# Moving the high-half casts of the split convolution operands for phase 2 and half of phase 3 from the Vector engine to GpSimd

A Trainium2 kernel in raw Bass, reviewed for correctness before it was run.

## The reference

~~~python
import numpy as np
import jax
import jax.numpy as jnp
def _softmax(x, axis=-1):
    return jax.nn.softmax(x, axis=axis)
def _gelu(x):
    return jax.nn.gelu(x, approximate=True)
def _silu(x):
    return jax.nn.silu(x)
def _sigmoid(x):
    return jax.nn.sigmoid(x)
def _layernorm(x, axis=-1, eps=1e-05):
    m = jnp.mean(x, axis=axis, keepdims=True)
    v = jnp.var(x, axis=axis, keepdims=True)
    return (x - m) / jnp.sqrt(v + eps)
def _scatter_add(tgt, idx, src, axis=0):
    return tgt.at[idx].add(src)
def _segment_sum(src, seg, n):
    return jax.ops.segment_sum(src, seg, n)
kernel_name = 'mk_conv_preact_d2_conv_nchw64_r2_4a0ae2'
def setup_inputs(seed: int=0):
    np.random.seed(seed)
    _w = jnp.asarray
    def _rec_inputs():
        import jax
        import jax.numpy as jnp
        _gk = jax.random.key(seed)
        x = 8.816e-06 + 1 * jax.random.normal(jax.random.fold_in(_gk, 1), (16, 32, 112, 112), jnp.float32)
        return x
    x = _rec_inputs()
    def _L0_conv_setup():
        import jax, jax.numpy as jnp
        import numpy as np
        def _dct2_matrix(n: int) -> jnp.ndarray:
            k = np.arange(n)[:, None].astype(np.float64)
            m = np.arange(n)[None, :].astype(np.float64)
            d = np.cos(np.pi * (2.0 * m + 1.0) * k / (2.0 * n))
            scale = np.full((n, 1), np.sqrt(2.0 / n))
            scale[0, 0] = np.sqrt(1.0 / n)
            return jnp.asarray((scale * d).astype(np.float32))
        key = jax.random.key(seed)
        x = jax.random.normal(key, (32, 32, 112, 112), dtype=jnp.float32)
        return {'x': x}
    _L0_conv_all = _L0_conv_setup()
    _L0_conv_in = {k: v for k, v in _L0_conv_all.items() if k in ()}
    del _L0_conv_all
    def _L1_conv_setup():
        import jax, jax.numpy as jnp
        import numpy as np
        B, C, H, W = (64, 32, 32, 32)
        GROUPS = 32
        EPS = 1e-05
        NUM_STEPS = 6
        T0, T1 = (0.0, 1.0)
        def _group_norm(x, w, b):
            bb, cc, hh, ww = x.shape
            xr = x.reshape(bb, GROUPS, cc // GROUPS, hh, ww)
            mu = xr.mean(axis=(2, 3, 4), keepdims=True)
            var = xr.var(axis=(2, 3, 4), keepdims=True)
            xn = (xr - mu) * jax.lax.rsqrt(var + EPS)
            xn = xn.reshape(bb, cc, hh, ww)
            return xn * w[None, :, None, None] + b[None, :, None, None]
        def _concat_conv(t, x, w, b):
            tt = jnp.full((x.shape[0], 1, x.shape[2], x.shape[3]), t, x.dtype)
            xt = jnp.concatenate([tt, x], axis=1)
            y = jax.lax.conv_general_dilated(xt, w, window_strides=(1, 1), padding=((1, 1), (1, 1)), dimension_numbers=('NCHW', 'OIHW', 'NCHW'))
            return y + b[None, :, None, None]
        key = jax.random.key(seed)
        k0, k1, k2 = jax.random.split(key, 3)
        fan_in = (C + 1) * 3 * 3
        scale = 1.0 / np.sqrt(fan_in)
        return {'x': jax.random.normal(k0, (B, C, H, W), jnp.float32), 'gn1_w': jnp.ones((C,), jnp.float32), 'gn1_b': jnp.zeros((C,), jnp.float32), 'conv1_w': jax.random.normal(k1, (C, C + 1, 3, 3), jnp.float32) * scale, 'conv1_b': jnp.zeros((C,), jnp.float32), 'gn2_w': jnp.ones((C,), jnp.float32), 'gn2_b': jnp.zeros((C,), jnp.float32), 'conv2_w': jax.random.normal(k2, (C, C + 1, 3, 3), jnp.float32) * scale, 'conv2_b': jnp.zeros((C,), jnp.float32), 'gn3_w': jnp.ones((C,), jnp.float32), 'gn3_b': jnp.zeros((C,), jnp.float32)}
    _L1_conv_all = _L1_conv_setup()
    _L1_conv_in = {k: v for k, v in _L1_conv_all.items() if k in ('gn1_w', 'gn1_b', 'conv1_w', 'conv1_b', 'gn2_w', 'gn2_b', 'conv2_w', 'conv2_b', 'gn3_w', 'gn3_b')}
    del _L1_conv_all
    return {'x': x, 'L1_conv_gn1_w': _L1_conv_in['gn1_w'], 'L1_conv_gn1_b': _L1_conv_in['gn1_b'], 'L1_conv_conv1_w': _L1_conv_in['conv1_w'], 'L1_conv_conv1_b': _L1_conv_in['conv1_b'], 'L1_conv_gn2_w': _L1_conv_in['gn2_w'], 'L1_conv_gn2_b': _L1_conv_in['gn2_b'], 'L1_conv_conv2_w': _L1_conv_in['conv2_w'], 'L1_conv_conv2_b': _L1_conv_in['conv2_b'], 'L1_conv_gn3_w': _L1_conv_in['gn3_w'], 'L1_conv_gn3_b': _L1_conv_in['gn3_b']}
def reference(x, L1_conv_gn1_w, L1_conv_gn1_b, L1_conv_conv1_w, L1_conv_conv1_b, L1_conv_gn2_w, L1_conv_gn2_b, L1_conv_conv2_w, L1_conv_conv2_b, L1_conv_gn3_w, L1_conv_gn3_b):
    import jax
    import jax.numpy as jnp
    def _L0_conv_ref(x):
        import jax, jax.numpy as jnp
        import numpy as np
        def _dct2_matrix(n: int) -> jnp.ndarray:
            k = np.arange(n)[:, None].astype(np.float64)
            m = np.arange(n)[None, :].astype(np.float64)
            d = np.cos(np.pi * (2.0 * m + 1.0) * k / (2.0 * n))
            scale = np.full((n, 1), np.sqrt(2.0 / n))
            scale[0, 0] = np.sqrt(1.0 / n)
            return jnp.asarray((scale * d).astype(np.float32))
        B, C, H, W = x.shape
        Dh = _dct2_matrix(H)
        Dw = _dct2_matrix(W)
        y = jnp.einsum('kh,bchw->bckw', Dh, x)
        y = jnp.einsum('lw,bckw->bckl', Dw, y)
        return y
    def _L1_conv_ref(x, gn1_w, gn1_b, conv1_w, conv1_b, gn2_w, gn2_b, conv2_w, conv2_b, gn3_w, gn3_b):
        import jax, jax.numpy as jnp
        import numpy as np
        B, C, H, W = (64, 32, 32, 32)
        GROUPS = 32
        EPS = 1e-05
        NUM_STEPS = 6
        T0, T1 = (0.0, 1.0)
        def _group_norm(x, w, b):
            bb, cc, hh, ww = x.shape
            xr = x.reshape(bb, GROUPS, cc // GROUPS, hh, ww)
            mu = xr.mean(axis=(2, 3, 4), keepdims=True)
            var = xr.var(axis=(2, 3, 4), keepdims=True)
            xn = (xr - mu) * jax.lax.rsqrt(var + EPS)
            xn = xn.reshape(bb, cc, hh, ww)
            return xn * w[None, :, None, None] + b[None, :, None, None]
        def _concat_conv(t, x, w, b):
            tt = jnp.full((x.shape[0], 1, x.shape[2], x.shape[3]), t, x.dtype)
            xt = jnp.concatenate([tt, x], axis=1)
            y = jax.lax.conv_general_dilated(xt, w, window_strides=(1, 1), padding=((1, 1), (1, 1)), dimension_numbers=('NCHW', 'OIHW', 'NCHW'))
            return y + b[None, :, None, None]
        def odefunc(t, y):
            h = jax.nn.relu(_group_norm(y, gn1_w, gn1_b))
            h = _concat_conv(t, h, conv1_w, conv1_b)
            h = jax.nn.relu(_group_norm(h, gn2_w, gn2_b))
            h = _concat_conv(t, h, conv2_w, conv2_b)
            return _group_norm(h, gn3_w, gn3_b)
        dt = (T1 - T0) / NUM_STEPS
        def step(y, t):
            return (y + dt * odefunc(t, y), None)
        ts = T0 + dt * jnp.arange(NUM_STEPS, dtype=x.dtype)
        y1, _ = jax.lax.scan(step, x, ts)
        return y1
    def _gn(v, G=32, eps=1e-05):
        B_, C_, H_, W_ = v.shape
        g = v.reshape(B_, G, C_ // G, H_, W_)
        m = jnp.mean(g, axis=(2, 3, 4), keepdims=True)
        s = jnp.var(g, axis=(2, 3, 4), keepdims=True)
        return ((g - m) / jnp.sqrt(s + eps)).reshape(v.shape)
    def _ln_c(v, eps=1e-06):
        m = jnp.mean(v, axis=1, keepdims=True)
        s = jnp.var(v, axis=1, keepdims=True)
        return (v - m) / jnp.sqrt(s + eps)
    def _ln_t(v, eps=1e-05):
        m = jnp.mean(v, axis=-1, keepdims=True)
        s = jnp.var(v, axis=-1, keepdims=True)
        return (v - m) / jnp.sqrt(s + eps)
    def _to_tokens(v):
        B_, C_, H_, W_ = v.shape
        return v.reshape(B_, C_, H_ * W_).transpose(0, 2, 1)
    def _from_tokens(t, like):
        B_, C_, H_, W_ = like.shape
        return t.transpose(0, 2, 1).reshape(B_, C_, H_, W_)
    x = x + _L0_conv_ref(_gn(x))
    x = x + _L1_conv_ref(_gn(x), L1_conv_gn1_w, L1_conv_gn1_b, L1_conv_conv1_w, L1_conv_conv1_b, L1_conv_gn2_w, L1_conv_gn2_b, L1_conv_conv2_w, L1_conv_conv2_b, L1_conv_gn3_w, L1_conv_gn3_b)
    return x
_drawn_inputs = setup_inputs
def setup_inputs(seed=0):
    import zlib
    import numpy as np
    out = dict(_drawn_inputs(seed))
    spreads = {'L1_conv_gn1_w': (1.0, 0.2),
     'L1_conv_gn1_b': (0.0, 0.27),
     'L1_conv_conv1_b': (0.0, 0.8),
     'L1_conv_gn2_w': (1.0, 0.2),
     'L1_conv_gn2_b': (0.0, 0.276),
     'L1_conv_conv2_b': (0.0, 0.8),
     'L1_conv_gn3_w': (1.0, 0.2),
     'L1_conv_gn3_b': (0.0, 0.1)}
    factors = {}
    for name, (base, spread) in spreads.items():
        noise = np.random.default_rng([zlib.crc32(name.encode()), seed]).standard_normal(out[name].shape)
        drawn = base * np.exp(spread * noise) if base else spread * noise
        out[name] = jnp.asarray(drawn.astype(out[name].dtype))
    for name, factor in factors.items():
        out[name] = (out[name] * factor).astype(out[name].dtype)
    return out
~~~

## The kernel before

This version passed the check below.

Parts that the change does not touch are left out, as marked.

~~~python
from contextlib import ExitStack
import numpy as np
import concourse.bass as bass
from concourse import mybir
F32 = mybir.dt.float32
F16 = mybir.dt.float16
BF16 = mybir.dt.bfloat16
I32 = mybir.dt.int32
ALU = mybir.AluOpType
ACT = mybir.ActivationFunctionType
AX_X = mybir.AxisListType.X
RMAX = bass.bass_isa.ReduceOp.max
C = 32
H = 112
NA = H // 2
NB = NA + 1
P = NA + 1
HALF = NA // 2
AROWS = NA + 3
SLOTS = 2
STEPS = 6
DT = 1.0 / STEPS
EPS = 1e-5
R = 7
NP = 4
SEG = R * NA
BANK = 512
CQ = C // 2
NBATCH = CQ // 4
PIECE = CQ * H * H // 128
Z1, Z2, Y, IZ, IY, X0 = range(6)
MID, FOUR, FIVE, LAST_MID, LAST = range(5)
STATS = {
    MID: [(Z1, 0), (Z1, 1), (X0, 0), (Z2, 0), (Z2, 1)],
    FOUR: [(Z1, 0), (Z1, 1), (Z2, 0), (Z2, 1), (IZ, 0)],
    FIVE: [(Z1, 0), (IZ, 1), (Z1, 1), (IY, 0), (Z2, 0), (IY, 1), (Z2, 1)],
    LAST_MID: [(Z1, 0), (Z1, 1), (Z2, 0), (Z2, 1)],
    LAST: [(Z1, 0), (Z1, 1), (Z2, 0), (Z2, 1)],
}
POSTS = {
    MID: [(Z1, 0), (Z1, 1), (Z2, 0), (Y, 0), (Z2, 1), (Y, 1)],
    FOUR: [(Z1, 0), (Z1, 1), (Z2, 0), (Y, 0), (Z2, 1), (Y, 1), (IZ, 0)],
    FIVE: [(Z1, 0), (IZ, 1), (Z1, 1), (IY, 0), (Z2, 0), (IY, 1), (Z2, 1)],
    LAST_MID: [(Z1, 0), (Z1, 1), (Z2, 0), (Y, 0), (Z2, 1), (Y, 1)],
    LAST: [(Z1, 0), (Z1, 1), (Z2, 0), (Z2, 1)],
}
PRES = {MID: [(Z1, 0), (Z1, 1)],
        FOUR: [(Z1, 0), (Z1, 1), (IZ, 0)],
        FIVE: [(Z1, 0), (IZ, 1), (Z1, 1)],
        LAST_MID: [(Z1, 0), (Z1, 1)],
        LAST: [(Z1, 0), (Z1, 1)]}
NPOST = 4
NHALF_STEPS = 11
MEAN, E2, MS, ES, CYZ, VAR, VE, RSTD, SC, BI, T1, T2 = range(12)
NCOV = 4
HI_ACT, HI_DVE = 10, 6
G1, B1, G2, B2, G3, B3, CB1, CB2 = range(8)
LO_ROW = 32
PHASES = (("X", 0), ("X", 1), ("Y", 0), ("X", 2), ("Y", 1), ("X", 3), ("Y", 2), ("Y", 3))
PAIR_BANKS = ((0, 1, 2, 0), (1, 2, 0, 1), (2, 0, 1, 2), (2, 0, 1, 2))
PAIR_LAG = ((3, 3, 3, 3), (3, 3, 3, 3), (3, 3, 3, 3), (1, 4, 4, 3))
TOP, BOTTOM, COLUMN = 0, NA, 2 * NA
RIM = 2 * NA + R + 1
def dct_matrix():
    k = np.arange(H)[:, None].astype(np.float64)
    m = np.arange(H)[None, :].astype(np.float64)
    d = np.cos(np.pi * (2.0 * m + 1.0) * k / (2.0 * H))
    scale = np.full((H, 1), np.sqrt(2.0 / H))
    scale[0, 0] = np.sqrt(1.0 / H)
    return (scale * d).astype(np.float32)
def constants():
    d = dct_matrix()
    dct = np.stack([d.T, d.T.reshape(H, NA, 2).transpose(0, 2, 1).reshape(H, H)], axis=1)
    p = np.arange(128)
    same = (p[:, None] % C == p[None, :] % C).astype(np.float32)
    mats = np.zeros((128, 3, 128), np.float32)
    mats[:, 0] = same / 4
# ... lines 78 to 80 left out
    for conv in range(2):
        for q in range(4):
            rx, ry = q // 2, q % 2
            top, left = ry == (1, 0)[conv], rx == 0
            for ky in range(3):
                for kx in range(3):
                    row = [0.0] * 8
                    if top and ky == 0:
                        row[0] = -1.0
                        row[1] = float(left and kx == 0)
                        row[2] = float(not left and kx == 2)
                    if not top and ky == 2:
                        row[3] = -1.0
                        row[4] = float(left and kx == 0)
                        row[5] = float(not left and kx == 2)
                    row[6] = -float(left and kx == 0)
                    row[7] = -float(not left and kx == 2)
                    coef[3 * ky + kx, conv, q, 0:8] = row
                    coef[3 * ky + kx, conv, q, LO_ROW:LO_ROW + 8] = row
# ... lines 100 to 107 left out
def build(nc, x, wt, w0, par, dct_c, mats_c, coef_c, ind_c, x1d, yd, out):
    B = x.shape[0]
    GROUPS = B // SLOTS
    NHALF = 2 * B
    HALVES = 2 * SLOTS
    with ExitStack() as ctx:
        def sb(name, shape, dt=F32):
            return ctx.enter_context(nc.sbuf_tensor(name, shape, dt))
        def pb(name, banks=1):
            return ctx.enter_context(nc.psum_tensor(name, [128, banks * BANK], F32))
        def sem(name):
            return ctx.enter_context(nc.semaphore(name))
# ... lines 120 to 144 left out
        FIRST, SECOND = (xs[:], xn[:], x1s[:], bn0[:], m0[:]), (xsb, xnb, x1b, bn0b[:], m0b[:])
# ... lines 146 to 168 left out
        xps0 = cps[:, 3 * BANK:4 * BANK]
        setup_in = sem("setup_in")
        s_set = sem("s_set")
        s_max = sem("s_max")
        s_rimps = sem("s_rimps")
        set_done = sem("set_done")
        pool_set = sem("pool_set")
        pads_zero = sem("pads_zero")
        cross_done = sem("cross_done")
        pair_done = sem("pair_done")
        evac_done = sem("evac_done")
        row_done = sem("row_done")
        bn_done = sem("bn_done")
        pre_done = sem("pre_done")
        stat_done = sem("stat_done")
        stat_read = sem("stat_read")
        post_done = sem("post_done")
        pow_done = sem("pow_done")
        r_done = sem("r_done")
        hi_act = sem("hi_act")
        hi_dve = sem("hi_dve")
        cov_done = sem("cov_done")
        yz_done = sem("yz_done")
        lo_done = sem("lo_done")
        wrap_copied = sem("wrap_copied")
        seam_copied = sem("seam_copied")
        fix_done = sem("fix_done")
        sp_gate = sem("sp_gate")
        bias_set = sem("bias_set")
        dve_gate = sem("dve_gate")
        pool_gate = sem("pool_gate")
        pe_gate = sem("pe_gate")
        yup_done = sem("yup_done")
        sq_done = sem("sq_done")
        fin_done = sem("fin_done")
        y_out = [sem(f"y_out{s}") for s in range(SLOTS)]
        y_new = [sem(f"y_new{s}") for s in range(SLOTS)]
        xa_in = [sem(f"xa_in{s}") for s in range(SLOTS)]
        ibn_done = sem("ibn_done")
        y0_done = sem("y0_done")
        isq_done = sem("isq_done")
        shift_set = sem("shift_set")
        xs_in = sem("xs_in")
# ... lines 212 to 230 left out
        out_tail = sem("out_tail")
        def conv_at(g, s, phase):
            return 1 + 4 * (STEPS * g + s) + phase
        def events_before(table, first, g, s, kind):
            mid, four, five = (len(table[k]) for k in (MID, FOUR, FIVE))
# ... lines 236 to 271 left out
        def part(t, k):
            return t[:, 0:NA * NA].rearrange("p (n m) -> p n m", n=2)[:, :, k * SEG:(k + 1) * SEG]
        def part_rows(t, k):
            return part(t, k).rearrange("p n (i j) -> p n i j", j=NA)
        def ha_rows(slot, l, k):
            v = ha[slot][:, l, P + 1:P + 1 + (AROWS - 1) * P].rearrange("p (n i j) -> p n i j", n=2, j=P)
            return v[:, :, R * k:R * (k + 1), 0:NA]
        def hb_rows(slot, l, k):
            v = hb[slot][:, l, 1:1 + NA * P].rearrange("p (n i j) -> p n i j", n=2, j=P)
            return v[:, :, R * k:R * (k + 1), 0:NA]
# ... lines 282 to 285 left out
        def _(sp):
# ... lines 287 to 314 left out
            def last_piece(g, n):
                at = bass.ds((n + NHALF - HALVES) % NHALF, 1)
                sp.wait_ge(out_done, 16 * n + 16)
                sp.sem_inc(sp_gate, 1)
                sp.wait_ge(isq_done, SLOTS * (g + 1) + 1)
                sp.dma_start(fin[:, 0, :], x1_piece[at].rearrange("a p n -> (a p) n")).then_inc(fin_in, 16)
                sp.dma_start(fin[:, 1, :], y_piece[at].rearrange("a p n -> (a p) n")).then_inc(fin_in, 16)
                sp.wait_ge(add_done, n + 2)
                sp.dma_start(out_piece[at].rearrange("a p n -> (a p) n"),
                             fin[:, 2, :]).then_inc(out_done, 16)
            sp.sem_inc(out_done, 16 * (HALVES + 1))
            sp.sem_inc(fin_in, 32 * HALVES)
            sp.sem_inc(x1_out, 16)
            load_first(0, 0)
            load_first(0, 1)
# ... lines 330 to 348 left out
            LG = GROUPS - 1
            with sp.Fori(0, LG) as g:
# ... lines 351 to 358 left out
                for slot in range(SLOTS):
                    store_state(g, slot)
                    sp.wait_ge(y_out[slot], 128 * g + 128)
                    sp.sem_inc(sp_gate, 1)
                    new_state(slot, SLOTS * (g + 1) + slot + 1)
            with sp.Fori(0, HALVES) as s:
# ... lines 365 to 391 left out
            sp.wait_ge(x1_out, 16 * first_place(HALVES * GROUPS) + 16)
        @block.gpsimd
        def _(pool):
            def rsqrt(slot, kind, n):
                at = Y if kind == IY else kind
                pool.wait_ge(post_done, NPOST * n + 2)
                nc.gpsimd.tensor_tensor(col(small, slot, at, RSTD), col(small, slot, at, VE),
                                        half[:, 0:1], ALU.pow).then_inc(pow_done, 1)
            def wrap_rows(slot, c, wraps, pows):
# ... lines 401 to 403 left out
                pool.wait_ge(lo_done, NP * c + 1)
                pool.sem_inc(pool_gate, 1)
                nc.gpsimd.tensor_copy(row(0, NA), row(0, 0)).then_inc(wrap_copied, 1)
                pool.wait_ge(wrap_copied, 3 * wraps + 1)
                pool.sem_inc(pool_gate, 1)
                nc.gpsimd.tensor_copy(row(2, NA), row(2, 0)).then_inc(wrap_copied, 1)
                pool.wait_ge(wrap_copied, 3 * wraps + 2)
                pool.sem_inc(pool_gate, 1)
                nc.gpsimd.memset(row(0, 0), 0.0).then_inc(wrap_copied, 1)
                pool.wait_ge(wrap_copied, 3 * wraps + 3)
                pool.sem_inc(pool_gate, 1)
                nc.gpsimd.memset(row(2, 0), 0.0).then_inc(fix_done, 1)
                pool.wait_ge(fix_done, c + 1)
            def seam(slot, c, seams, pows):
                def row(p, idx):
                    return ha[slot][p * 64:(p + 1) * 64, :, idx * P + 1:idx * P + 1 + NA]
                pool.wait_ge(pow_done, pows)
                pool.wait_ge(lo_done, NP * c + 1)
                pool.sem_inc(pool_gate, 1)
                nc.gpsimd.tensor_copy(row(0, HALF + 1), row(1, HALF + 2)).then_inc(seam_copied, 1)
                pool.wait_ge(seam_copied, seams + 1)
                pool.sem_inc(pool_gate, 1)
                nc.gpsimd.tensor_copy(row(1, HALF + 1), row(0, HALF + 2)).then_inc(fix_done, 1)
                pool.wait_ge(fix_done, c + 1)
            def per_channel(v):
                return v.rearrange("p (c o) -> p c o", o=1).broadcast_to([H, CQ, H])
            def half_rsqrt(n, m):
                pool.wait_ge(s_m0, NHALF_STEPS * (n + 1))
                nc.gpsimd.tensor_tensor(m[:, 4, 0:CQ], m[:, 3, CQ:2 * CQ], half[0:H, :], ALU.pow).then_inc(pow0, 1)
            def normalise_half(n):
                pool.wait_ge(pow0, n + 1)
                nc.gpsimd.tensor_tensor(m0[:, 6, CQ:2 * CQ], m0[:, 6, 0:CQ], m0[:, 4, 0:CQ], ALU.mult
                                        ).then_inc(s_nb, 1)
                pool.wait_ge(s_nb, n - HALVES + 1)
                pool.sem_inc(pool_gate, 1)
                for c in range(CQ):
                    last = nc.gpsimd.tensor_scalar(xn[:, c, :], xs[:, c, :], m0[:, 4, c:c + 1],
                                                   m0[:, 6, CQ + c:CQ + c + 1], ALU.mult, ALU.add)
                last.then_inc(xn_done, 1)
            def setup():
                for slot in range(SLOTS):
                    pool.memset(ha[slot][:].bitcast(F32), 0.0).then_inc(pool_set, 1)
                    pool.memset(hb[slot][:].bitcast(F32), 0.0).then_inc(pool_set, 1)
                pool.wait_ge(s_max, 1)
                for conv in range(2):
                    nc.gpsimd.partition_all_reduce(epsc[:, conv:conv + 1], small[:, 0, conv, 0:1], 128, RMAX
                                                   ).then_inc(pool_set, 1)
            pool.memset(half[:], -0.5).then_inc(pool_set, 1)
            pool.wait_ge(pool_set, 1)
            for image in range(SLOTS):
                half_rsqrt(2 * image, m0)
                nc.gpsimd.tensor_tensor(xn[:], xs[:], per_channel(m0[:, 2, 0:CQ]), ALU.subtract).then_inc(s_xn, 1)
                half_rsqrt(2 * image + 1, m0b)
                pool.wait_ge(s_xn, 2 * image + 1)
                nc.gpsimd.tensor_tensor(xn[:], xn[:], per_channel(m0[:, 4, 0:CQ]), ALU.mult).then_inc(s_xn, 1)
                if image == 0:
                    setup()
            pool.wait_ge(pool_set, 1 + 2 * SLOTS + 2)
            rsqrt(0, IZ, 0)
            rsqrt(0, IY, 1)
            seam(0, 0, 0, 2)
            rsqrt(1, IZ, 2)
            rsqrt(1, IY, 3)
            seam(1, 1, 1, 4)
            def step(g, s, kind):
                first = posts_before(g, s, kind)
                def rsqrt_of(what, slot):
                    n = first + POSTS[kind].index((what, slot))
                    rsqrt(slot, what, n)
                    return n + 1
                fixes = 2 * (STEPS * g + s)
                pows = rsqrt_of(Z1, 0)
                wrap_rows(0, conv_at(g, s, 1), fixes, pows)
                if kind == FIVE:
                    rsqrt_of(IZ, 1)
                pows = rsqrt_of(Z1, 1)
                wrap_rows(1, conv_at(g, s, 2), fixes + 1, pows)
                if kind == MID:
                    half_rsqrt(HALVES * (g + 1) + s, m0)
                    normalise_half(HALVES * (g + 1) + s)
                if kind == FIVE:
                    rsqrt_of(IY, 0)
                rsqrt_of(Z2, 0)
                if kind == LAST:
                    rsqrt_of(Z2, 1)
                    return
                pows = rsqrt_of(*((IY, 1) if kind == FIVE else (Y, 0)))
                seam(0, conv_at(g, s, 3), fixes + 2, pows)
                pows = rsqrt_of(Z2, 1)
                if kind != FIVE:
                    pows = rsqrt_of(Y, 1)
                seam(1, conv_at(g, s, 4), fixes + 3, pows)
                if kind == FOUR:
                    rsqrt_of(IZ, 0)
            with pool.Fori(0, GROUPS - 1) as g:
                with pool.Fori(0, HALVES) as s:
                    step(g, s, MID)
                step(g, 4, FOUR)
                step(g, 5, FIVE)
            with pool.Fori(0, STEPS - 1) as s:
                step(GROUPS - 1, s, LAST_MID)
            step(GROUPS - 1, 5, LAST)
            pool.wait_ge(x1_tail, 16 * HALVES)
            pool.wait_ge(y_tail[0], 32)
            for k in range(2):
                tail_sum(nc.gpsimd, 0, k)
        @block.scalar
        def _(act):
            def set_bias(conv, t, n):
# ... lines 513 to 519 left out
                act.wait_ge(bias_set, 2 * n + 2)
            def evacuate(slot, conv, phase, k, c):
                act.wait_ge(pair_done, NP * c + k + 1)
                at = 2 * BANK * PAIR_BANKS[phase][k]
                def move(dst, src, parts=slice(0, 128), **more):
                    return nc.scalar.activation(dst, src, ACT.Identity, bias=bias_now[parts, conv:conv + 1], **more)
# ... lines 526 to 542 left out
            def activate(slot, kind, k, hi=True):
                src = {Z1: z, Y: y, IY: xa}[kind][slot]
                coefs = dict(bias=col(small, slot, kind, BI), scale=col(small, slot, kind, SC))
                if hi:
                    dst = (hb_rows if kind == Z1 else ha_rows)(slot, 0, k)
                    nc.scalar.activation(dst, part_rows(src, k), ACT.Relu, **coefs).then_inc(hi_act, 1)
                nc.scalar.activation(part(z[slot], k), part(src, k), ACT.Relu, **coefs).then_inc(r_done, 1)
            def start_state(slot, n, post):
                act.wait_ge(post_done, post)
                nc.scalar.activation(xa[slot][:], xa[slot][:], ACT.Identity, bias=col(small, slot, IZ, BI),
                                     scale=col(small, slot, IZ, SC), accum_out=isum[:, slot, 0:1]
                                     ).then_inc(y0_done, 1)
            def start_squares(slot, n, adds=None):
                act.wait_ge(y0_done, n + 1)
                act.wait_ge(isq_done, n + 1)
                unread = z[1][:, 0:NA * NA]
                if adds is not None:
                    act.wait_ge(add_done, adds)
                    unread = fin[:, 0:2, :].rearrange("p a n -> p (a n)")
                nc.scalar.activation(unread, xa[slot][:], ACT.Square,
                                     accum_out=isum[:, slot, 1:2]).then_inc(isq_done, 1)
            def batch_copy(b, n, src):
                act.wait_ge(t_done, n + 1)
                nc.scalar.copy(ts[:, b % 2, :, :].rearrange("p c k -> p (c k)"), src[0:H, 0:4 * H]
                               ).then_inc(ts_done, 1)
            act.sem_inc(isq_done, 1)
            act.sem_inc(sq_done, 2)
            act.sem_inc(ts_done, 1)
            for n in range(HALVES):
                for b in range(NBATCH):
# ... lines 573 to 588 left out
            def step(g, s, kind):
# ... lines 590 to 600 left out
                def state_part(slot, k, hi):
# ... lines 602 to 604 left out
                    activate(slot, what, k, hi)
                c = conv_at(g, s, 0)
                set_bias(1, s, sets)
                if kind == FIVE:
# ... lines 609 to 618 left out
                if kind == FIVE:
                    start_squares(0, SLOTS * (g + 1), HALVES * (g + 1) + 1)
                c = conv_at(g, s, 1)
                if kind == FIVE:
                    start_state(1, SLOTS * (g + 1) + 1, posted(IZ, 1))
# ... lines 624 to 636 left out
                if kind == FIVE:
                    start_squares(1, SLOTS * (g + 1) + 1, HALVES * (g + 1) + 1)
                c = conv_at(g, s, 2)
                if kind != LAST:
                    set_bias(0, s + 1 if kind != FIVE else 0, sets + 1)
# ... lines 642 to 691 left out
        def _(dve):
# ... lines 693 to 710 left out
            def setup_bounds():
# ... lines 712 to 731 left out
                settled()
                link(nc.vector.tensor_scalar(nmx, mx, -1.0, None, ALU.mult))
                link(nc.vector.tensor_tensor(mx, mx, nmx, ALU.max))
                nc.vector.tensor_reduce(small[:, 0, 0:2, 0], mx.rearrange("p (k v) -> p v k", v=2), AX_X, ALU.max
                                        ).then_inc(s_max, 1)
            def setup_weights():
# ... lines 738 to 741 left out
                power_of_two(epsc[:, 0:2], s_fl, s_inv)
                link(nc.vector.tensor_scalar(scale, s_inv, 2.0 ** 13, None, ALU.mult))
                dve.wait_ge(s_rimps, 1)
                gs = z[0][:, 600:856].rearrange("p (v n) -> p v n", v=2)
                box, cb = sm[:, 8:10], sm[:, 10:12]
                for conv in range(2):
                    at = scale[:, conv:conv + 1]
                    go(nc.vector.tensor_scalar(gb[:, 6 + conv:7 + conv], at, at, EPS, ALU.mult, ALU.mult))
                    go(nc.vector.tensor_scalar(wi[:, conv, :], wi[:, conv, :], at, None, ALU.mult))
                    go(nc.vector.tensor_scalar(gs[:, conv, :], rim_ps[:, 128 * conv:128 * (conv + 1)], at, None, ALU.mult))
                    go(nc.vector.tensor_scalar(box[:, conv:conv + 1], box_ps[:, conv:conv + 1], at, None, ALU.mult))
                    go(nc.vector.tensor_scalar(cb[:, conv:conv + 1], prm[:, CB1 + conv:CB1 + conv + 1], at, None,
                                               ALU.mult))
                settled()
# ... lines 756 to 759 left out
                for k in range(STEPS):
                    t = float(np.float32(DT) * np.float32(k))
                    for conv in range(2):
                        go(nc.vector.tensor_scalar(cbias[:, conv, k:k + 1], box[:, conv:conv + 1], t,
                                                   cb[:, conv:conv + 1], ALU.mult, ALU.add))
                    go(nc.vector.tensor_scalar(gk[:, :, k, :], gs, t, None, ALU.mult))
                settled()
                go(nc.vector.tensor_tensor(hi[:, :, 1, :], wi, hi[:, :, 0, :], ALU.subtract))
# ... lines 768 to 788 left out
            def power_of_two(v, fl, inv):
                link(nc.vector.tensor_scalar(v, v, 1e-18, 1e18, ALU.max, ALU.min))
                link(nc.vector.tensor_scalar(fl.bitcast(I32), v.bitcast(I32), 0x7F800000, None, ALU.bitwise_and))
                link(nc.vector.tensor_scalar(inv.bitcast(I32), fl.bitcast(I32), -1.0, float(254 << 23),
                                             ALU.mult, ALU.add))
            def pre(slot, kind, groups, n):
                src = (bni if kind == IZ else bn)[slot]
                dve.sem_inc(dve_gate, 1)
                nc.vector.bn_aggr(col(small, slot, kind, MEAN, 2), src[:, 0:groups, :].rearrange("p a b -> p (a b)")
                                  ).then_inc(pre_done, 1)
                dve.wait_ge(pre_done, 2 * n + 1)
                nc.vector.scalar_tensor_tensor(out=col(small, slot, kind, E2), in0=col(small, slot, kind, MEAN),
                                               scalar=col(small, slot, kind, MEAN), in1=col(small, slot, kind, E2),
                                               op0=ALU.mult, op1=ALU.add).then_inc(pre_done, 1)
            def post(slot, kind, ev, n, last=False, meanwhile=None):
                done = NPOST * n
                at = Y if kind == IY else kind
# ... lines 806 to 827 left out
                dve.wait_ge(pow_done, n + 1)
                nc.vector.tensor_scalar(col(small, slot, kind, SC), col(small, slot, at, RSTD), gamma, None,
                                        ALU.mult).then_inc(post_done, 1)
                dve.wait_ge(post_done, done + 3)
# ... lines 832 to 834 left out
            def post_state(slot, ev, n, covs, meanwhile):
# ... lines 836 to 845 left out
                nc.vector.tensor_scalar(a(VE), a(VAR), 0.0, gb[:, 7:8], ALU.max, ALU.add).then_inc(post_done, 1)
                nc.vector.tensor_scalar(a(T1), a(MS), 2.0, None, ALU.mult).then_inc(cov_done, 1)
                dve.wait_ge(cov_done, mine + 1)
                nc.vector.scalar_tensor_tensor(out=a(T2), in0=a(T1), scalar=v(MS), in1=a(CYZ),
                                               op0=ALU.mult, op1=ALU.subtract, reverse1=True).then_inc(cov_done, 1)
                dve.wait_ge(pow_done, n + 1)
                nc.vector.tensor_scalar(alpha, a(RSTD), gb[:, 4:5], None, ALU.mult).then_inc(post_done, 1)
                dve.wait_ge(post_done, done + 3)
                dve.wait_ge(cov_done, mine + 2)
                nc.vector.scalar_tensor_tensor(out=a(T1), in0=a(VAR), scalar=alpha, in1=a(T2),
                                               op0=ALU.mult, op1=ALU.add).then_inc(post_done, 1)
                dve.wait_ge(post_done, done + 4)
                nc.vector.scalar_tensor_tensor(out=v(VAR), in0=a(T1), scalar=alpha, in1=v(VAR),
                                               op0=ALU.mult, op1=ALU.add).then_inc(post_done, 1)
                dve.wait_ge(post_done, done + NPOST + 1)
                nc.vector.tensor_scalar(v(VE), v(VAR), 0.0, EPS, ALU.max, ALU.add).then_inc(post_done, 1)
                nc.vector.scalar_tensor_tensor(out=shift[:, slot:slot + 1], in0=a(MS), scalar=alpha,
                                               in1=shift[:, slot:slot + 1], op0=ALU.mult, op1=ALU.subtract,
                                               reverse1=True).then_inc(cov_done, 1)
                nc.vector.scalar_tensor_tensor(out=v(MS), in0=a(MS), scalar=alpha, in1=v(MS),
                                               op0=ALU.mult, op1=ALU.add).then_inc(cov_done, 1)
                meanwhile()
                dve.wait_ge(pow_done, n + 2)
                nc.vector.tensor_scalar(v(SC), v(RSTD), gb[:, 0:1], None, ALU.mult).then_inc(post_done, 1)
                dve.wait_ge(post_done, done + NPOST + 3)
                dve.wait_ge(cov_done, mine + 4)
                nc.vector.scalar_tensor_tensor(out=v(BI), in0=v(MS), scalar=v(SC), in1=gb[:, 1:2],
                                               op0=ALU.mult, op1=ALU.subtract, reverse1=True).then_inc(post_done, 1)
            def split(slot, conv, k, c, hi_by_act=None, hi_by_dve=None):
                lo, hi = (ha_rows, hb_rows)[conv](slot, 1, k), (ha_rows, hb_rows)[conv](slot, 0, k)
                src = part_rows(z[slot], k)
                dve.wait_ge(r_done, NP * c + k + 1)
                if hi_by_act is None:
                    nc.vector.tensor_copy(hi, src).then_inc(hi_dve, 1)
                    dve.wait_ge(hi_dve, hi_by_dve + 1)
                else:
                    dve.wait_ge(hi_act, hi_by_act + 1)
                nc.vector.tensor_tensor(lo, src, hi, ALU.subtract).then_inc(lo_done, 1)
            def euler(slot, k):
                nc.vector.scalar_tensor_tensor(out=part(y[slot], k), in0=part(z[slot], k),
                                               scalar=col(small, slot, Z2, SC), in1=part(y[slot], k),
                                               op0=ALU.mult, op1=ALU.add).then_inc(yup_done, 1)
            def products(slot, k, c, n):
                dve.wait_ge(evac_done, NP * c + k + 1)
                dve.wait_ge(yz_done, n + 1)
                nc.vector.scalar_tensor_tensor(out=unread_yz[:, k % 2], in0=part(z[slot], k), scalar=2.0,
                                               in1=part(y[slot], k), op0=ALU.mult, op1=ALU.mult,
                                               accum_out=zsum[:, slot, k, 2:3]).then_inc(yz_done, 1)
            def last_add(n):
                dve.wait_ge(fin_in, 32 * n + 32)
                o = fin[:, 2, :].rearrange("p (n j r) -> p n r j", j=NA, r=2)
                a = fin[:, 0, :].rearrange("p (n r j) -> p n r j", j=NA, r=2)
                b = fin[:, 1, :].rearrange("p (n r j) -> p n r j", j=NA, r=2)
                nc.vector.tensor_tensor(o, a, b, ALU.add).then_inc(add_done, 1)
# ... lines 900 to 936 left out
            def half_post(n, ev, buffers=FIRST):
# ... lines 938 to 942 left out
                nc.vector.tensor_tensor(m0[:, 3, 0:CQ], m0[:, 2, 0:CQ], m0[:, 2, 0:CQ], ALU.mult).then_inc(s_m0, 1)
                nc.vector.tensor_scalar(m0[:, 6, 0:CQ], m0[:, 2, 0:CQ], -1.0, None, ALU.mult).then_inc(s_m0, 1)
                dve.wait_ge(s_m0, b + 9)
                nc.vector.tensor_tensor(m0[:, 4, CQ:2 * CQ], m0[:, 2, CQ:2 * CQ], m0[:, 3, 0:CQ], ALU.subtract
# ... lines 947 to 950 left out
            def half_add(b, n, src, buffers=FIRST):
# ... lines 952 to 954 left out
                nc.vector.tensor_tensor(x1s[:, 4 * b:4 * b + 4], src[0:H, 0:4 * H].rearrange(
                    "p (c r j) -> p c r j", c=4, r=2), xv, ALU.add).then_inc(x1_done, 1)
            dve.sem_inc(x1_done, 1)
            dve.sem_inc(yz_done, 2)
            dve.sem_inc(add_done, HALVES + 1)
            dve.sem_inc(stat_read, 1)
            go(nc.vector.memset(zero[:], 0.0))
            go(nc.vector.memset(ones[:], 1.0))
# ... lines 963 to 972 left out
                    setup_bounds()
                else:
                    setup_weights()
                dve.wait_ge(s_xnb, 2 * image + 1)
                dve.wait_ge(pow0, 2 * image + 2)
                nc.vector.tensor_tensor(xnb, xnb, rstd, ALU.mult).then_inc(s_xnb, 1)
                for k, (buffers, left) in enumerate(((FIRST, x1_out), (SECOND, x1b_out))):
                    if image > 0:
                        dve.wait_ge(left, 16 * image + (16, 0)[k])
                    for b in range(NBATCH):
                        if image == 1:
                            place_weights(k, b)
                            if NBATCH * k + b < 7:
                                start_stats(0, 0, (NBATCH * k + b,))
                        half_add(b, NBATCH * (2 * image + k) + b, xps0, buffers)
            dve.wait_ge(ibn_done, 1)
            pre(0, IZ, 7, 0)
            post(0, IZ, HALVES, 0)
            finish_setup()
            post(0, IY, HALVES + 1, 1)
            for k in range(NP):
                split(0, 0, k, 0, None, k)
            pair_stats(0, 0, 0)
            pair_stats(0, 1, 0)
            start_stats(1, 0, range(7))
            dve.wait_ge(ibn_done, 2)
            pre(1, IZ, 7, 1)
            post(1, IZ, HALVES + 2, 2)
            pair_stats(0, 2, 0)
            pair_stats(0, 3, 0)
            post(1, IY, HALVES + 3, 3)
            for k in range(NP):
                split(1, 0, k, 1, None, NP + k)
            def step(g, s, kind, adds=False):
                u = STEPS * g + s
                hn = HALVES * (g + 1) + s
                yz = 2 * NP * (5 * g + s)
                keeps = kind not in (FIVE, LAST)
                def pre_of(what, slot, groups):
                    pre(slot, what, groups, pres_before(g, s, kind) + PRES[kind].index((what, slot)))
                def post_of(what, slot, meanwhile=None):
                    post(slot, what, stats_before(g, s, kind) + STATS[kind].index((what, slot)),
                         posts_before(g, s, kind) + POSTS[kind].index((what, slot)), meanwhile=meanwhile)
                def stats_of(phase, k):
                    pair_stats((1, None, None, 0)[phase], k, conv_at(g, s, phase), 1 + 2 * u + (phase == 3))
                def products_of(phase, k):
                    if keeps:
                        products(phase - 1, k, conv_at(g, s, phase), yz + NP * (phase - 1) + k)
                def split_for(phase, k):
                    slot, conv = ((1, 0), (0, 1), (1, 1), (0, 0), (1, 0))[phase]
                    by_act = by_dve = None
                    if phase == 1:
                        by_act = HI_ACT * u + k
                    elif phase == 2:
                        by_dve = 2 * NP + HI_DVE * u + k
                    elif phase == 3 and k < 2:
                        by_dve = 2 * NP + HI_DVE * u + NP + k
                    elif phase == 3:
                        by_act = HI_ACT * u + NP + k - 2
                    else:
                        by_act = HI_ACT * u + NP + 2 + k
                    split(slot, conv, k, conv_at(g, s, phase), by_act, by_dve)
                def update(slot, meanwhile):
                    if keeps:
                        post_state(slot, stats_before(g, s, kind) + STATS[kind].index((Z2, slot)),
                                   posts_before(g, s, kind) + POSTS[kind].index((Z2, slot)),
                                   2 * (5 * g + s) + slot, meanwhile)
                        return
                    post_of(Z2, slot)
                    dve.wait_ge(post_done, NPOST * (posts_before(g, s, kind) + POSTS[kind].index((Z2, slot)) + 1))
                    if kind == FIVE:
                        nc.vector.tensor_copy(shift[:, slot:slot + 1], gb[:, 5:6]).then_inc(shift_set, 1)
                    meanwhile()
                dve.wait_ge(bn_done, 1 + 2 * u)
                pre_of(Z1, 0, 9)
                post_of(Z1, 0)
                if kind == FIVE:
                    dve.wait_ge(ibn_done, SLOTS * (g + 1) + 2)
                    pre_of(IZ, 1, 7)
                stats_of(0, 0)
                split_for(1, 0)
                if kind == MID:
                    dve.wait_ge(xs_in, 16 * first_place(hn) + 16)
# ... lines 1056 to 1067 left out
                split_for(1, 3)
                post_of(Z1, 1, meanwhile=(lambda: half_stats(range(8, 12))) if kind == MID else None)
                if kind == MID:
                    half_stats(range(12, CQ))
# ... lines 1072 to 1155 left out
        def _(pe):
# ... lines 1157 to 1172 left out
            def conv_phase(slot, conv, c, bank, what, k, between, ready):
# ... lines 1174 to 1230 left out
                last.then_inc(cross_done if what == "X" else pair_done, 1)
            def convolve(slot, conv, phase, c, sets, between=None, first=False):
                between = between or {}
                for i, (what, k) in enumerate(PHASES):
                    def ready():
# ... lines 1236 to 1245 left out
                        if not first:
                            pe.wait_ge(evac_done, NP * c + k + 1 - PAIR_LAG[phase][k])
                        elif k == NP - 1:
                            pe.wait_ge(evac_done, 1)
# ... lines 1250 to 1357 left out
def kernel(**inputs):
# ... lines 1359 to 1365 left out
    wt = _np.concatenate([_np.tile(v[1:].reshape(C, 9 * C), (4, 1)) for v in w], axis=1)
    w0 = _np.zeros((128, 256), _np.float32)
    w0[0:9] = _np.concatenate([_np.tile(v[0].reshape(9, C), (1, 4)) for v in w], axis=1)
    par = _np.tile(_np.stack([inputs[pre + k] for k in (
# ... lines 1370 to 1375 left out
    for name, a in arrays.items():
        a = _np.ascontiguousarray(a)
        feed[f"in_{name}_dram"] = a
        aps.append(nc.dram_tensor(f"in_{name}_dram", a.shape, _mybir.dt.from_np(a.dtype), kind="ExternalInput").ap())
    B = x.shape[0]
    x1d = nc.dram_tensor("x1_dram", (B, C, H, 2, NA), _mybir.dt.float32, kind="Internal").ap()
    yd = nc.dram_tensor("y_dram", (B, C, H, 2, NA), _mybir.dt.float32, kind="Internal").ap()
    out = nc.dram_tensor("out_0_dram", x.shape, _mybir.dt.float32, kind="ExternalOutput").ap()
# ... lines 1384 to 1387 left out
~~~

## The change

Each convolution operand is kept as a 16-bit high part plus a 16-bit remainder. Six of the high-part casts in every step that is not LAST were done by the Vector engine. The change gives those six to GpSimd as `cast`, counted on a new semaphore `hi_pool`, and leaves the Vector engine only the subtraction that forms the remainder. The setup splits stay on the Vector engine and keep `hi_dve`.

~~~diff
--- before.py
+++ after.py
@@ -52,9 +52,9 @@
 NPOST = 4
 NHALF_STEPS = 11
 MEAN, E2, MS, ES, CYZ, VAR, VE, RSTD, SC, BI, T1, T2 = range(12)
 NCOV = 4
-HI_ACT, HI_DVE = 10, 6
+HI_ACT, HI_POOL = 10, 6
 G1, B1, G2, B2, G3, B3, CB1, CB2 = range(8)
 LO_ROW = 32
 PHASES = (("X", 0), ("X", 1), ("Y", 0), ("X", 2), ("Y", 1), ("X", 3), ("Y", 2), ("Y", 3))
 PAIR_BANKS = ((0, 1, 2, 0), (1, 2, 0, 1), (2, 0, 1, 2), (2, 0, 1, 2))
@@ -186,8 +186,9 @@
         pow_done = sem("pow_done")
         r_done = sem("r_done")
         hi_act = sem("hi_act")
         hi_dve = sem("hi_dve")
+        hi_pool = sem("hi_pool")
         cov_done = sem("cov_done")
         yz_done = sem("yz_done")
         lo_done = sem("lo_done")
         wrap_copied = sem("wrap_copied")
@@ -424,8 +425,12 @@
                 pool.wait_ge(seam_copied, seams + 1)
                 pool.sem_inc(pool_gate, 1)
                 nc.gpsimd.tensor_copy(row(1, HALF + 1), row(0, HALF + 2)).then_inc(fix_done, 1)
                 pool.wait_ge(fix_done, c + 1)
+            def cast(slot, conv, k, c):
+                pool.wait_ge(r_done, NP * c + k + 1)
+                pool.sem_inc(pool_gate, 1)
+                nc.gpsimd.tensor_copy((ha_rows, hb_rows)[conv](slot, 0, k), part_rows(z[slot], k)).then_inc(hi_pool, 1)
             def per_channel(v):
                 return v.rearrange("p (c o) -> p c o", o=1).broadcast_to([H, CQ, H])
             def half_rsqrt(n, m):
                 pool.wait_ge(s_m0, NHALF_STEPS * (n + 1))
@@ -476,9 +481,12 @@
                 wrap_rows(0, conv_at(g, s, 1), fixes, pows)
                 if kind == FIVE:
                     rsqrt_of(IZ, 1)
                 pows = rsqrt_of(Z1, 1)
+                cast(1, 1, 0, conv_at(g, s, 2))
                 wrap_rows(1, conv_at(g, s, 2), fixes + 1, pows)
+                for k in (1, 2, 3):
+                    cast(1, 1, k, conv_at(g, s, 2))
                 if kind == MID:
                     half_rsqrt(HALVES * (g + 1) + s, m0)
                     normalise_half(HALVES * (g + 1) + s)
                 if kind == FIVE:
@@ -487,8 +495,10 @@
                 if kind == LAST:
                     rsqrt_of(Z2, 1)
                     return
                 pows = rsqrt_of(*((IY, 1) if kind == FIVE else (Y, 0)))
+                cast(0, 0, 0, conv_at(g, s, 3))
+                cast(0, 0, 1, conv_at(g, s, 3))
                 seam(0, conv_at(g, s, 3), fixes + 2, pows)
                 pows = rsqrt_of(Z2, 1)
                 if kind != FIVE:
                     pows = rsqrt_of(Y, 1)
@@ -870,13 +880,15 @@
                 dve.wait_ge(post_done, done + NPOST + 3)
                 dve.wait_ge(cov_done, mine + 4)
                 nc.vector.scalar_tensor_tensor(out=v(BI), in0=v(MS), scalar=v(SC), in1=gb[:, 1:2],
                                                op0=ALU.mult, op1=ALU.subtract, reverse1=True).then_inc(post_done, 1)
-            def split(slot, conv, k, c, hi_by_act=None, hi_by_dve=None):
+            def split(slot, conv, k, c, hi_by_act=None, hi_by_pool=None, hi_by_dve=None):
                 lo, hi = (ha_rows, hb_rows)[conv](slot, 1, k), (ha_rows, hb_rows)[conv](slot, 0, k)
                 src = part_rows(z[slot], k)
                 dve.wait_ge(r_done, NP * c + k + 1)
-                if hi_by_act is None:
+                if hi_by_pool is not None:
+                    dve.wait_ge(hi_pool, hi_by_pool + 1)
+                elif hi_by_act is None:
                     nc.vector.tensor_copy(hi, src).then_inc(hi_dve, 1)
                     dve.wait_ge(hi_dve, hi_by_dve + 1)
                 else:
                     dve.wait_ge(hi_act, hi_by_act + 1)
@@ -990,9 +1002,9 @@
             post(0, IZ, HALVES, 0)
             finish_setup()
             post(0, IY, HALVES + 1, 1)
             for k in range(NP):
-                split(0, 0, k, 0, None, k)
+                split(0, 0, k, 0, None, None, k)
             pair_stats(0, 0, 0)
             pair_stats(0, 1, 0)
             start_stats(1, 0, range(7))
             dve.wait_ge(ibn_done, 2)
@@ -1001,9 +1013,9 @@
             pair_stats(0, 2, 0)
             pair_stats(0, 3, 0)
             post(1, IY, HALVES + 3, 3)
             for k in range(NP):
-                split(1, 0, k, 1, None, NP + k)
+                split(1, 0, k, 1, None, None, NP + k)
             def step(g, s, kind, adds=False):
                 u = STEPS * g + s
                 hn = HALVES * (g + 1) + s
                 yz = 2 * NP * (5 * g + s)
@@ -1019,20 +1031,20 @@
                     if keeps:
                         products(phase - 1, k, conv_at(g, s, phase), yz + NP * (phase - 1) + k)
                 def split_for(phase, k):
                     slot, conv = ((1, 0), (0, 1), (1, 1), (0, 0), (1, 0))[phase]
-                    by_act = by_dve = None
+                    by_act = by_pool = None
                     if phase == 1:
                         by_act = HI_ACT * u + k
                     elif phase == 2:
-                        by_dve = 2 * NP + HI_DVE * u + k
+                        by_pool = HI_POOL * u + k
                     elif phase == 3 and k < 2:
-                        by_dve = 2 * NP + HI_DVE * u + NP + k
+                        by_pool = HI_POOL * u + NP + k
                     elif phase == 3:
                         by_act = HI_ACT * u + NP + k - 2
                     else:
                         by_act = HI_ACT * u + NP + 2 + k
-                    split(slot, conv, k, conv_at(g, s, phase), by_act, by_dve)
+                    split(slot, conv, k, conv_at(g, s, phase), by_act, by_pool)
                 def update(slot, meanwhile):
                     if keeps:
                         post_state(slot, stats_before(g, s, kind) + STATS[kind].index((Z2, slot)),
                                    posts_before(g, s, kind) + POSTS[kind].index((Z2, slot)),
~~~

## The check

The check is the build for the chip, then a run in the instruction-level simulator with its race detector on. The run must end, and the outputs must be finite and agree with the reference within bounds. The ways it can end:

A. it passes
B. a data race: two accesses to the same memory (SBUF, PSUM or DRAM) that nothing orders, a PSUM bank conflict among them
C. a semaphore race: a wait that different increments can meet, or an increment or clear that is not ordered with a wait and can change what the wait sees
D. deadlock or hang: instructions wait on each other for ever, whether the build finds the cycle, the simulator stops, or the run times out
E. NaN or inf turns up in an output or on the way
F. wrong values: finite, but they differ from the reference by more than the check allows
G. a read of memory that was never written or still holds another tile's data, or an access out of bounds
H. the build refuses the kernel: no space, an operand or instruction that the hardware rules do not allow, or a check of the builder such as low-precision accumulation
I. the chip stops the program with an error

## The review, before the run

**Counts of `hi_pool`.** Each step that is not LAST issues `cast(1, 1, 0..3)` and then `cast(0, 0, 0..1)`, six increments in all. The waits are `HI_POOL * u + k + 1` for phase 2 and `HI_POOL * u + NP + k + 1` for phase 3, with `HI_POOL = 6` and `u = STEPS * g + s`. For u=0 that gives 1..4 and 5, 6; for u=1 it gives 7..10 and 11, 12. LAST returns before the phase 3 casts and nothing follows it. Only GpSimd increments the semaphore, in program order. `hi_dve` now reaches 8 in setup, and its waits are 1..8. Safe.

**Cast input `z[slot]`.** ACT writes it, and `pool.wait_ge(r_done, NP * c + k + 1)` is the wait the Vector copy used. ACT overwrites the part when it evacuates the same convolution, after `pair_done`. The chain is cast, `hi_pool`, Vector subtraction, `lo_done`, PE, `pair_done`, ACT. It assumes PE gates operand parts on `lo_done`; that code is not shown, but the old Vector read of `z` relied on the same gate.

**Cast output `ha`/`hb`, high plane.** Older readers outside GpSimd are PE and the Vector subtraction of convolution c-4. ACT has evacuated that convolution before it raises `r_done` for c, so the new write is ordered behind both. The Vector engine reads the new value after `dve.wait_ge(hi_pool, hi_by_pool + 1)`.

**Against `wrap_rows` and `seam`.** Both read part 0, and both wait `lo_done >= NP * c + 1`, which now implies that cast 0 has completed. That also covers one GpSimd instruction reading partitions another core wrote. `wrap_rows` ends on `fix_done` before casts 1 to 3. `cast(0, 0, 1)` can still be in flight at the seam: it writes rows 8..14 and 37..43 of `ha`, while the seam touches rows 29 and 30. No bytes are shared. ACT and Vector already wrote parts with the same interleaving beside the seam in the passing version.

**Deadlock on the in-order GpSimd queue.**
- Cast 0 precedes `wrap_rows(1, ...)`, which needs the remainder of part 0. The order is right.
- Casts 1..3 now precede `half_rsqrt`, `normalise_half` and the Z2 rsqrt. They need only `r_done` of phase 2, from ACT activations of Z1 slot 1. This closes a cycle if ACT or PE needs this step's `xn_done` before those four activations end. The X0 statistic comes after Z1 slot 1 in `STATS[MID]`, so the transform work should follow, in phases 2 and 3.
- In MID, FOUR and LAST_MID the phase 3 casts follow rsqrt of (Y, 0). That rsqrt is needed before the activation they read, so it cannot come too late.
- In FIVE the casts follow `rsqrt_of(IY, 1)`, while the activation they read needs (IY, 0). If the Vector program has `split_for(3, 0)` or `split_for(3, 1)` ahead of the IY slot 1 post, the Vector engine waits on `hi_pool`, GpSimd waits on `post_done`, and neither moves. Previously either order worked, since the Vector engine made its own high part.

That FIVE ordering deserves the least trust, because the Vector lines that decide it are left out. The seam for slot 0 already stood behind this rsqrt and gates phase 3. That suggests the IY post is placed early, while ACT is making the activation.

**Operands and build.** `cast` uses the same four-dimensional patterns the Vector copy used, both operands in SBUF, with no PSUM involved. The wait values are linear in g and s, like those of `wrap_rows`. One semaphore is added. `pool_gate` grows by at most six more per step over 48 steps, which is harmless. A leftover use of `HI_DVE` in hidden lines would fail to build, but its visible uses are all replaced.

**Numerics.** The remainder subtracts the high part actually stored, so a rounding difference in the cast would be compensated. No new uninitialised read: both planes are zeroed in setup and every valid element of a part is rewritten.

Chances: A 0.69, B 0.06, C 0.02, D 0.17, E 0.01, F 0.02, G 0.01, H 0.02, I 0.00.

Forecast: A

## The result

The version failed with a data race.

~~~text
RaceCondition: Serialization hazard (Pool instruction with Q7 core 4 reading SBUF partitions 64-79 then Pool instruction with Q7 core 0 reading SBUF partitions 64-79): the earlier instruction is Pool instruction #66 and engine Pool is only synchronized with Pool instructions through #65 when the current instruction issues; two Q7 cores both reading, or both writing, the same 16 SBUF partitions at the same time can corrupt data and hang the Pool engine (seen on trn2 hardware). Make the Pool engine wait for the earlier instruction's completion before it issues the current one.
Earlier instruction:
I-682 :  PL TensorCopy out=[dt.float16@ha0_set+457:[[6732, 128], [1653, 2], [57, 7], [1, 56]]] in=[dt.float32@z0_set+392:[[3192, 128], [1568, 2], [1, 392]]]  update:S[hi_pool]++1
Current instruction:
I-688 :  PL TensorCopy out=[dt.float16@ha0_set+1654:[[6732, 64], [3366, 2], [1, 56]]] in=[dt.float16@ha0_set+432559:[[6732, 64], [3366, 2], [1, 56]]]  update:S[seam_copied]++1
~~~

## The repair

A later version passed the same check. Against the failing version:

~~~diff
--- before.py
+++ after.py
@@ -420,22 +420,23 @@
                     return ha[slot][p * 64:(p + 1) * 64, :, idx * P + 1:idx * P + 1 + NA]
                 pool.wait_ge(pow_done, pows)
                 pool.wait_ge(lo_done, NP * c + 1)
                 pool.sem_inc(pool_gate, 1)
                 nc.gpsimd.tensor_copy(row(0, HALF + 1), row(1, HALF + 2)).then_inc(seam_copied, 1)
                 pool.wait_ge(seam_copied, seams + 1)
                 pool.sem_inc(pool_gate, 1)
                 nc.gpsimd.tensor_copy(row(1, HALF + 1), row(0, HALF + 2)).then_inc(fix_done, 1)
                 pool.wait_ge(fix_done, c + 1)
-            def cast(slot, conv, k, c):
+            def cast(slot, conv, k, c, n):
                 pool.wait_ge(r_done, NP * c + k + 1)
                 pool.sem_inc(pool_gate, 1)
                 nc.gpsimd.tensor_copy((ha_rows, hb_rows)[conv](slot, 0, k), part_rows(z[slot], k)).then_inc(hi_pool, 1)
+                pool.wait_ge(hi_pool, n + 1)
             def per_channel(v):
                 return v.rearrange("p (c o) -> p c o", o=1).broadcast_to([H, CQ, H])
             def half_rsqrt(n, m):
                 pool.wait_ge(s_m0, NHALF_STEPS * (n + 1))
                 nc.gpsimd.tensor_tensor(m[:, 4, 0:CQ], m[:, 3, CQ:2 * CQ], half[0:H, :], ALU.pow).then_inc(pow0, 1)
             def normalise_half(n):
                 pool.wait_ge(pow0, n + 1)
                 nc.gpsimd.tensor_tensor(m0[:, 6, CQ:2 * CQ], m0[:, 6, 0:CQ], m0[:, 4, 0:CQ], ALU.mult
                                         ).then_inc(s_nb, 1)
@@ -471,39 +472,43 @@
             rsqrt(1, IY, 3)
             seam(1, 1, 1, 4)
             def step(g, s, kind):
                 first = posts_before(g, s, kind)
                 def rsqrt_of(what, slot):
                     n = first + POSTS[kind].index((what, slot))
                     rsqrt(slot, what, n)
                     return n + 1
                 fixes = 2 * (STEPS * g + s)
+                casts = HI_POOL * (STEPS * g + s)
                 pows = rsqrt_of(Z1, 0)
                 wrap_rows(0, conv_at(g, s, 1), fixes, pows)
                 if kind == FIVE:
                     rsqrt_of(IZ, 1)
                 pows = rsqrt_of(Z1, 1)
-                cast(1, 1, 0, conv_at(g, s, 2))
+                cast(1, 1, 0, conv_at(g, s, 2), casts)
                 wrap_rows(1, conv_at(g, s, 2), fixes + 1, pows)
                 for k in (1, 2, 3):
-                    cast(1, 1, k, conv_at(g, s, 2))
+                    cast(1, 1, k, conv_at(g, s, 2), casts + k)
                 if kind == MID:
                     half_rsqrt(HALVES * (g + 1) + s, m0)
                     normalise_half(HALVES * (g + 1) + s)
                 if kind == FIVE:
                     rsqrt_of(IY, 0)
                 rsqrt_of(Z2, 0)
                 if kind == LAST:
                     rsqrt_of(Z2, 1)
                     return
-                pows = rsqrt_of(*((IY, 1) if kind == FIVE else (Y, 0)))
-                cast(0, 0, 0, conv_at(g, s, 3))
-                cast(0, 0, 1, conv_at(g, s, 3))
+                if kind != FIVE:
+                    pows = rsqrt_of(Y, 0)
+                cast(0, 0, 0, conv_at(g, s, 3), casts + NP + 0)
+                cast(0, 0, 1, conv_at(g, s, 3), casts + NP + 1)
+                if kind == FIVE:
+                    pows = rsqrt_of(IY, 1)
                 seam(0, conv_at(g, s, 3), fixes + 2, pows)
                 pows = rsqrt_of(Z2, 1)
                 if kind != FIVE:
                     pows = rsqrt_of(Y, 1)
                 seam(1, conv_at(g, s, 4), fixes + 3, pows)
                 if kind == FOUR:
                     rsqrt_of(IZ, 0)
             with pool.Fori(0, GROUPS - 1) as g:
                 with pool.Fori(0, HALVES) as s:
~~~

## Which parts matter

Each of these was run through the same check:

- only the part of the repair at lines 480 to 480 (from `pows = rsqrt_of(Z1, 0)`) of the failing version: failed with a data race, as before
- the repair without its part at lines 433 to 433 (from `def per_channel(v):`) of the failing version: failed with a data race, as before

## Why

**The two instructions.** The message can be decoded from the code. The earlier instruction writes `ha0_set+457`. `ha_rows` starts at `P + 1` = 58, and part 1 lies 7 rows of 57 further on: 58 + 399 = 457. It reads `z0_set+392`, which is `SEG` = 7 * 56, once. So it is `cast(0, 0, 1, conv_at(g, s, 3))`, over 128 partitions.

The current instruction writes offset 1654 = 29 * 57 + 1, which is `row(0, HALF + 1)`. It reads 432559 = 64 * 6732 + 30 * 57 + 1, which is `row(1, HALF + 2)`. So it is the first copy of `seam`. It moves partitions 64-127 to 0-63.

**Which core touches what.** In the cast, Q7 core 4 reads partitions 64-79. In the seam copy, by the message, core 0 reads partitions 64-79. Two cores read the same 16 partitions, and the checker demands that the first instruction has completed before the second is issued. Shared bytes play no part: one reads `z0`, the other `ha0`.

**What was ordered.** In code order GpSimd issues `cast(0, 0, 0, ...)`, `cast(0, 0, 1, ...)`, then `seam(0, ...)`. Before its first copy the seam waits twice:
- `pool.wait_ge(pow_done, pows)` covers the power instruction, which stands before both casts.
- `pool.wait_ge(lo_done, NP * c + 1)` needs the Vector subtraction of part 0, which waited for `hi_pool` of cast 0. This covers cast 0.

Nothing covers cast 1; its remainder would raise `lo_done` to `NP * c + 2`. That fits the text: the earlier instruction is #66 and Pool "is only synchronized with Pool instructions through #65", which by this order is cast 0. Issue order on the GpSimd queue does not help: the GPSIMD Engine Reference of the Trainium skill says a core may start the next Pool instruction while other cores still work on the previous one.

Before the change the instruction just ahead of this seam was the power instruction whose count is `pows`, so the seam waited for it. The change put two casts after that instruction and left the seam's waits alone.

**The repair.** The line that removes the fault is `pool.wait_ge(hi_pool, n + 1)` at the end of `cast`. GpSimd now stops until its own cast has signalled completion, so cast 1 is finished on all cores before the seam is issued. This is a cure, since a real completion is awaited. The run of the repair without this line failed with the race as before, so the rest of this repair does not suffice without the line.

The new parameter `n`, `casts = HI_POOL * (STEPS * g + s)` and the changed call arguments only give that wait its number: `casts` to `casts + 3`, then `casts + NP + 0` and `casts + NP + 1`. The run with the `casts` line alone failed as before; there it only sets an unused name.

The move of `rsqrt_of(IY, 1)` behind the casts in FIVE does not cure the race, because it was present in the run that still failed.

**Not settled.** No run has the wait without the FIVE move, so whether the old order would have blocked later is open. It is also open whether all six casts need the wait. By the argument above, one wait for `casts + NP + 2` just before the phase 3 seam should clear the printed message (not run).

## On a chip

The tool message says that two Q7 cores reading the same 16 partitions at the same time can corrupt data and hang the Pool engine, and that this was seen on trn2 hardware, so real harm is possible. The skill's GPSIMD page confirms that consecutive Pool instructions are not a barrier between cores, but it speaks of stale reads and not of two reads; no chip run of this kernel is shown.

## The review in hindsight

The review forecast A and gave B 0.06. It reached the very pair the tool reported and dismissed it: "`cast(0, 0, 1)` can still be in flight at the seam", then "No bytes are shared." The row numbers were right, but the test was the wrong one. It assumed that two GpSimd instructions in flight conflict only over common bytes, and it likened the pair to ACT and Vector writing beside the seam, which are not Q7 cores.

The code had a visible sign. `seam` opens with `pool.wait_ge(pow_done, pows)`, and in FIVE `pows` is the count for (IY, 1), a slot 1 value that the slot 0 seam does not use as data. The wait makes sense as a wait for the Pool instruction just ahead. `seam` and `wrap_rows` also end with `pool.wait_ge(fix_done, c + 1)`, and `seam` reads one half of the partitions while it writes the other. Asking which instruction now stands directly before the seam would have shown that cast 1 has no wait.

The `lo_done` argument for cast 0 was sound and agrees with the "#65" of the message. The place it trusted least, the FIVE order, is changed in the repair, but no run shows whether it was a fault.

## What to carry to other kernels

When work is added to the GpSimd queue, look at every instruction there whose input or output starts at a partition other than 0, or that moves data across partitions. For the Pool instructions ahead of it, and for those behind it, check that a completion is awaited in between, even when no byte is shared: two Q7 cores both reading, or both writing, the same 16 partitions is enough for the checker. A wait in the old code that names the last Pool instruction no longer does so once something is put in between, so recount which instruction each such wait covers.
